# Token-ranking stage of the pre-norm linear-attention and mixture-of-depths kernel: row counts taken from the Vector engine's accumulator, and rank results moved to their own PSUM banks

A Trainium2 kernel in raw Bass, reviewed for correctness before it was run.

## The reference

~~~python
import numpy as np
import jax
import jax.numpy as jnp
def _softmax(x, axis=-1):
    return jax.nn.softmax(x, axis=axis)
def _gelu(x):
    return jax.nn.gelu(x, approximate=True)
def _silu(x):
    return jax.nn.silu(x)
def _sigmoid(x):
    return jax.nn.sigmoid(x)
def _layernorm(x, axis=-1, eps=1e-05):
    m = jnp.mean(x, axis=axis, keepdims=True)
    v = jnp.var(x, axis=axis, keepdims=True)
    return (x - m) / jnp.sqrt(v + eps)
def _scatter_add(tgt, idx, src, axis=0):
    return tgt.at[idx].add(src)
def _segment_sum(src, seg, n):
    return jax.ops.segment_sum(src, seg, n)
kernel_name = 'mk_seq_preln_d1_jaxref_r8_1e9da8'
def setup_inputs(seed: int=0):
    np.random.seed(seed)
    _w = jnp.asarray
    def _L0_attn_setup():
        import jax, jax.numpy as jnp
        import numpy as np
        B, S, D, H = (2, 256, 128, 16)
        DEPTH = D // H
        EPS = 1e-06
        def _split_heads(t):
            b, s, _ = t.shape
            return t.reshape(b, s, H, DEPTH).transpose(0, 2, 1, 3)
        key = jax.random.key(seed)
        ks = jax.random.split(key, 6)
        glorot = lambda k: jax.random.uniform(k, (D, D), jnp.float32, -1.0, 1.0) * np.sqrt(6.0 / (D + D))
        return {'x': jax.random.normal(ks[0], (B, S, D), jnp.float32), 'Wq': glorot(ks[1]), 'bq': jnp.zeros((D,), jnp.float32), 'Wk': glorot(ks[2]), 'bk': jnp.zeros((D,), jnp.float32), 'Wv': glorot(ks[3]), 'bv': jnp.zeros((D,), jnp.float32), 'Wo': glorot(ks[4]), 'bo': jnp.zeros((D,), jnp.float32), 'gamma': jnp.ones((D,), jnp.float32), 'beta': jnp.zeros((D,), jnp.float32)}
    _L0_attn_in = _L0_attn_setup()
    def _L0_ffn_setup():
        import jax, jax.numpy as jnp
        import numpy as np
        CAPACITY_RATIO = 0.75
        key = jax.random.key(seed)
        k1, k2, k3 = jax.random.split(key, 3)
        B, L, D = (4, 1024, 128)
        x = jax.random.normal(k1, (B, L, D), dtype=jnp.float32)
        w_router = jax.random.normal(k2, (D,), dtype=jnp.float32) * 0.02
        w_block = jax.random.normal(k3, (D, D), dtype=jnp.float32) * 0.02
        return {'x': x, 'w_router': w_router, 'w_block': w_block}
    _L0_ffn_in = _L0_ffn_setup()
    _d = {'L0_attn_x': _L0_attn_in['x'], 'L0_attn_Wq': _L0_attn_in['Wq'], 'L0_attn_bq': _L0_attn_in['bq'], 'L0_attn_Wk': _L0_attn_in['Wk'], 'L0_attn_bk': _L0_attn_in['bk'], 'L0_attn_Wv': _L0_attn_in['Wv'], 'L0_attn_bv': _L0_attn_in['bv'], 'L0_attn_Wo': _L0_attn_in['Wo'], 'L0_attn_bo': _L0_attn_in['bo'], 'L0_attn_gamma': _L0_attn_in['gamma'], 'L0_attn_beta': _L0_attn_in['beta'], 'L0_ffn_w_router': _L0_ffn_in['w_router'], 'L0_ffn_w_block': _L0_ffn_in['w_block']}
    _x0 = _d['L0_attn_x']
    _d['L0_attn_x'] = jax.random.normal(jax.random.fold_in(jax.random.key(seed), 1), (4, 1024, 128), dtype=_x0.dtype)
    del _x0
    return _d
def reference(L0_attn_x, L0_attn_Wq, L0_attn_bq, L0_attn_Wk, L0_attn_bk, L0_attn_Wv, L0_attn_bv, L0_attn_Wo, L0_attn_bo, L0_attn_gamma, L0_attn_beta, L0_ffn_w_router, L0_ffn_w_block):
    def _L0_attn_ref(x, Wq, bq, Wk, bk, Wv, bv, Wo, bo, gamma, beta):
        import jax, jax.numpy as jnp
        import numpy as np
        B, S, D, H = (2, 256, 128, 16)
        DEPTH = D // H
        EPS = 1e-06
        def _split_heads(t):
            b, s, _ = t.shape
            return t.reshape(b, s, H, DEPTH).transpose(0, 2, 1, 3)
        b, s, d = x.shape
        q = _split_heads(x @ Wq + bq)
        k = _split_heads(x @ Wk + bk)
        v = _split_heads(x @ Wv + bv)
        q = jax.nn.elu(q) + 1.0
        k = jax.nn.elu(k) + 1.0
        k = k / jnp.sqrt(jnp.sum(k * k, axis=-1, keepdims=True) + EPS)
        scores = jnp.einsum('bhqd,bhkd->bhqk', q, k)
        attn = jnp.einsum('bhqk,bhkd->bhqd', scores, v)
        attn = attn.transpose(0, 2, 1, 3).reshape(b, s, d)
        out = attn @ Wo + bo
        y = x + out
        mu = jnp.mean(y, axis=-1, keepdims=True)
        var = jnp.mean(jnp.square(y - mu), axis=-1, keepdims=True)
        return (y - mu) / jnp.sqrt(var + EPS) * gamma + beta
    def _L0_ffn_ref(x, w_router, w_block):
        import jax, jax.numpy as jnp
        import numpy as np
        CAPACITY_RATIO = 0.75
        B, L, D = x.shape
        k = max(1, int(L * CAPACITY_RATIO))
        scores = jnp.einsum('bld,d->bl', x, w_router)
        _, top_idx = jax.lax.top_k(scores, k)
        selected = jnp.take_along_axis(x, top_idx[:, :, None], axis=1)
        processed = jax.nn.gelu(jnp.einsum('bkd,de->bke', selected, w_block))
        batch_idx = jnp.arange(B)[:, None]
        out = x.at[batch_idx, top_idx].set(processed)
        return out
    x = L0_attn_x
    x = x + _L0_attn_ref(_layernorm(x, axis=-1), L0_attn_Wq, L0_attn_bq, L0_attn_Wk, L0_attn_bk, L0_attn_Wv, L0_attn_bv, L0_attn_Wo, L0_attn_bo, L0_attn_gamma, L0_attn_beta)
    x = x + _L0_ffn_ref(_layernorm(x, axis=-1), L0_ffn_w_router, L0_ffn_w_block)
    return x
_drawn_inputs = setup_inputs
def setup_inputs(seed=0):
    import zlib
    import numpy as np
    out = dict(_drawn_inputs(seed))
    spreads = {'L0_attn_bq': (0.0, 0.1),
     'L0_attn_bk': (0.0, 0.1),
     'L0_attn_bv': (0.0, 0.1),
     'L0_attn_bo': (0.0, 0.1),
     'L0_attn_gamma': (1.0, 0.2),
     'L0_attn_beta': (0.0, 0.1)}
    factors = {}
    for name, (base, spread) in spreads.items():
        noise = np.random.default_rng([zlib.crc32(name.encode()), seed]).standard_normal(out[name].shape)
        drawn = base * np.exp(spread * noise) if base else spread * noise
        out[name] = jnp.asarray(drawn.astype(out[name].dtype))
    for name, factor in factors.items():
        out[name] = (out[name] * factor).astype(out[name].dtype)
    return out
~~~

## The kernel before

This version passed the check below.

Parts that the change does not touch are left out, as marked.

~~~python
from contextlib import ExitStack
import concourse.bass as bass
from concourse import mybir
ALU = mybir.AluOpType
ACT = mybir.ActivationFunctionType
F32 = mybir.dt.float32
BF16 = mybir.dt.bfloat16
I32 = mybir.dt.int32
P = 128
HEADS, DEPTH = 16, 8
LN_EPS = 1e-5
ATTN_EPS = 1e-6
CAPACITY = 0.75
TH = 4
def preln_linear_attention_mod_ffn(nc, x, wq, bq, wk, bk, wv, bv, wo, bo, gamma, beta, w_router, w_block, out):
    B, L, D = x.shape
    assert D == P and HEADS * DEPTH == D and L % (2 * TH * P) == 0
    T = L // P
    U = B * T // TH
    HW = TH * P
    KEEP = max(1, int(L * CAPACITY))
    assert T == 2 * TH
    KRING = 6
    XL = 2
    Y_BANKS = (3, 3, 2, 5, 4, 3, 4, 3)
    early = [("equal", 0, 0, HW)] + [("le", J, P * J, HW) for J in range(TH)]
    late = [("equal", TH, HW, 2 * HW)] + [("le", J, max(P * J, HW), 2 * HW) for J in range(T)]
    PIECES = len(early) + len(late)
    x_v = x.rearrange("b (t p) d -> b p t d", p=P)
    out_v = out.rearrange("b (t p) d -> b p t d", p=P)
    with ExitStack() as ctx:
        def sb(name, shape, dt=F32):
            return ctx.enter_context(nc.sbuf_tensor(name, shape, dt))
        def sem(name):
            return ctx.enter_context(nc.semaphore(name))
        x_sb = sb("x_sb", [P, B * T, D])
        norm_sb = sb("norm_sb", [P, B * T, D])
        hT = sb("hT", [P, U, HW])
        qT = sb("qT", [P, U, HW])
        exp_q = sb("exp_q", [P, 2, HW])
        exp_k = sb("exp_k", [P, 2, HW])
        k_sb = sb("k_sb", [P, KRING, TH, D])
        k2_sb = sb("k2_sb", [P, 2, TH * HEADS, DEPTH])
# ... lines 44 to 47 left out
        k_tmp = sb("k_tmp", [P, T * HEADS])
        k_rnorm = sb("k_rnorm", [P, T * HEADS])
        v_sb = sb("v_sb", [P, KRING, TH, D])
        vk_sb = sb("vk_sb", [P, 2, P])
        M_sb = sb("M_sb", [P, B, P])
        yn_sb = sb("yn_sb", [P, 2, TH, D])
        h2T = sb("h2T", [P, 2, HW])
        g_sb = sb("g_sb", [P, B * T, D])
        s_col = sb("s_col", [P, B * T])
        s_row = sb("s_row", [P, B, T * P])
        beats = sb("beats", [P, 2, T, T * P], BF16)
        ties = sb("ties", [P, 2, T, P], BF16)
        rank_sb = sb("rank_sb", [P, 2, 2 * T])
        part_sums = sb("part_sums", [P, T * P], BF16)
        ident16 = sb("ident16", [P, P], BF16)
        ones16 = sb("ones16", [P, P], BF16)
        later_tiles = sb("later_tiles", [P, T], BF16)
        dropped = sb("dropped", [P, 2, T], I32)
        bn1 = sb("bn1", [P, B, T // 2, 6])
        bn2 = sb("bn2", [P, U + XL, T // 2, 6])
        r1 = sb("r1", [P, B, T])
        var1, root1, root1b = sb("var1", [P, B, T]), sb("root1", [P, B, T]), sb("root1b", [P, B, T])
        shift1 = sb("shift1", [P, B, T])
        r2 = sb("r2", [P, U + XL, T])
        shift2 = sb("shift2", [P, U + XL, T])
        var2 = sb("var2", [P, U + XL, T])
        minus_half = sb("minus_half", [P, 1])
# ... lines 75 to 79 left out
        minus1 = sb("minus1", [P, 1])
        ones_rows = sb("ones_rows", [P, HW], BF16)
        wq_sb = sb("wq_sb", [P, P])
        wkv_sb = sb("wkv_sb", [P, 2 * P])
# ... lines 84 to 91 left out
        bank = ctx.enter_context(nc.psum_tensor("bank", [P, 8, HW], F32))
        Q_BANK = 2
# ... lines 94 to 96 left out
        def z_ps():
            return bank[:, 6:8, 0:2 * (P + 1)].rearrange("p a (t c) -> p a t c", c=P + 1)
        x_in = [sem(f"x_in{b}") for b in range(2 * B)]
        wq_in, wkv_in, wo_in, wz_in = sem("wq_in"), sem("wkv_in"), sem("wo_in"), sem("wz_in")
        bias_in, gb_in = sem("bias_in"), sem("gb_in")
        out_stored = sem("out_stored")
        pool_chain = sem("pool_chain")
        dve_chain = sem("dve_chain")
        ident_set, lower_set, mask_set = sem("ident_set"), sem("lower_set"), sem("mask_set")
        dve_const, bias_set = sem("dve_const"), sem("bias_set")
        r1_done, h_done, h_done_act = sem("r1_done"), sem("h_done"), sem("h_done_act")
        t_fulls, t_frees = (sem("t0_full"), sem("t1_full")), (sem("t0_free"), sem("t1_free"))
        vk_full, vk_done = sem("vk_full"), sem("vk_done")
        q_full, expq_done, q_done = sem("q_full"), sem("expq_done"), sem("q_done")
        kv_full, expk_done, k_done, k2_done = sem("kv_full"), sem("expk_done"), sem("k_done"), sem("k2_done")
        rnorm_done, kn_done, v_done = sem("rnorm_done"), sem("kn_done"), sem("v_done")
        xb_done = sem("xb_done")
        var_done, root_done, lnv_done = sem("var_done"), sem("root_done"), sem("lnv_done")
        ssq_done, seed_done, ln_done = sem("ssq_done"), sem("seed_done"), sem("ln_done")
        rest_var, rest_root, later_set = sem("rest_var"), sem("rest_root"), sem("later_set")
        var2_done, root2_done = sem("var2_done"), sem("root2_done")
        y_full, r2_done, yn_done = sem("y_full"), sem("r2_done"), sem("yn_done")
        x1_done, h2_done = sem("x1_done"), sem("h2_done")
        z_full, gelu_done, s_col_done = sem("z_full"), sem("gelu_done"), sem("s_col_done")
        beats_done, ties_done = sem("beats_done"), sem("ties_done")
        dropped_done, merged, gelu_sums, norm_sums = sem("dropped_done"), sem("merged"), sem("gelu_sums"), sem("norm_sums")
        T_USES = (
            (("h", 0), ("h", 1), ("h", 2), ("h", 3), ("h", 4), ("h", 5), ("h", 6), ("h", 7), ("h2", 0),
             ("h2", 1), ("h2", 2), ("h2", 3), ("h2", 4), ("h2", 5), ("tb", 0), ("h2", 6), ("h2", 7), ("tb", 1),
             ("tb", 2), ("tb", 3),),
            (("M", 0), ("M", 1), ("M", 2), ("M", 3), ("s", 0), ("s", 1), ("s", 2), ("s", 3), ("ta", 0),
             ("s", 4), ("r", 0), ("s", 5), ("ta", 1), ("s", 6), ("r", 1), ("s", 7), ("ta", 2), ("r", 2),
             ("ta", 3), ("r", 3),))
        t_at = {use: at for uses in T_USES for at, use in enumerate(uses)}
        BANK_OF = {"h": 0, "h2": 0, "tb": 0, "M": 1, "s": 1, "ta": 1, "r": 1}
        def t_bank(use):
            return bank[:, BANK_OF[use[0]], :]
        def stats(bn, group):
            v = bn[:, group].rearrange("p g (e s) -> p (g e) s", s=3)
            return v[:, :, 1], v[:, :, 2]
        def pairs(ap, g):
            return ap[:, 2 * g:2 * g + 2, :].rearrange("p t d -> p d t")
        block = ctx.enter_context(nc.Block())
        @block.sync
        def _(sp):
            for u in range(U):
                b, a = u // 2, TH * (u % 2)
# ... lines 144 to 153 left out
            sp.wait_ge(out_stored, 16 * U)
        @block.gpsimd
        def _(pool):
            chain = [0]
            def link(ins):
                chain[0] += 1
                ins.then_inc(pool_chain, 1)
                pool.wait_ge(pool_chain, chain[0])
            for n, vec in enumerate((bq, bk, bv, bo)):
                pool.dma_start(bias_f[:, n * P:(n + 1) * P], vec.partition_broadcast(3)).then_inc(bias_in, 16)
            link(nc.gpsimd.memset(minus_half[:], -0.5))
            link(nc.gpsimd.memset(ident[:], 0.0))
            nc.gpsimd.affine_select(out=ident[:], in_=ident[:], compare_op=ALU.not_equal, fill=1.0, base=0,
                                    pattern=[[-1, P]], channel_multiplier=1).then_inc(ident_set, 1)
            link(nc.gpsimd.memset(minus_later[:], -1.0))
            nc.gpsimd.affine_select(out=minus_later[:], in_=minus_later[:], compare_op=ALU.is_ge, fill=0.0, base=-1,
                                    pattern=[[-1, 2]], channel_multiplier=1).then_inc(later_set, 1)
            def masks():
                for J in range(T):
                    nc.gpsimd.memset(later_tiles[:, J:J + 1], float(T - J))
                nc.gpsimd.memset(ones16[:], 1.0)
                link(nc.gpsimd.memset(ident16[:], 0.0))
                link(nc.gpsimd.affine_select(out=ident16[:], in_=ident16[:], compare_op=ALU.not_equal, fill=1.0, base=0,
                                             pattern=[[-1, P]], channel_multiplier=1))
                link(nc.gpsimd.memset(lower[:], 1.0))
                nc.gpsimd.affine_select(out=lower[:], in_=lower[:], compare_op=ALU.is_gt, fill=0.0, base=0,
                                        pattern=[[1, P]], channel_multiplier=-1).then_inc(lower_set, 1)
                link(nc.gpsimd.memset(head_mask[:], 1.0))
                link(nc.gpsimd.affine_select(out=head_mask[:], in_=head_mask[:], compare_op=ALU.is_ge, fill=0.0, base=0,
                                             pattern=[[-DEPTH, HEADS], [0, DEPTH]], channel_multiplier=1))
                nc.gpsimd.affine_select(out=head_mask[:], in_=head_mask[:], compare_op=ALU.is_ge, fill=0.0,
                                        base=DEPTH - 1, pattern=[[DEPTH, HEADS], [0, DEPTH]],
                                        channel_multiplier=-1).then_inc(mask_set, 1)
            def key_sums(u):
                s, b = u % 2, u // 2
                pool.wait_ge(k2_done, u + 1)
                k2 = k2_sb[:, s]
                o = k_ssq[:, b % 2, s * TH * HEADS:(s + 1) * TH * HEADS]
                link(nc.gpsimd.tensor_tensor(k_add4[:, s], k2[:, :, 0:4], k2[:, :, 4:8], ALU.add))
                link(nc.gpsimd.tensor_tensor(k_add2[:, s], k_add4[:, s, :, 0:2], k_add4[:, s, :, 2:4], ALU.add))
                if u % 2 == 0 and b >= 2:
                    pool.wait_ge(rnorm_done, b - 1)
                link(nc.gpsimd.tensor_tensor(o, k_add2[:, s, :, 0], k_add2[:, s, :, 1], ALU.add))
                nc.gpsimd.tensor_scalar(o, o, 1.0, ATTN_EPS, ALU.mult, ALU.add).then_inc(ssq_done, 1)
            def rest_of_x_roots():
                pool.wait_ge(rest_var, 1)
                nc.gpsimd.tensor_tensor(r1[:, 2:B], var1[:, 2:B], minus_half[:].unsqueeze(2).to_broadcast([P, B - 2, T]),
                                        ALU.pow).then_inc(rest_root, 1)
            def roots(s):
# ... lines 203 to 206 left out
            def add_beta(u):
                pool.wait_ge(h_done_act if u % 2 else h_done, u // 2 + 1)
                if u == 0:
                    pool.wait_ge(gb_in, 32)
                a = TH * u
                nc.gpsimd.tensor_tensor(x_sb[:, a:a + TH], x_sb[:, a:a + TH],
                                        beta_sb[:].unsqueeze(1).to_broadcast([P, TH, D]), ALU.add).then_inc(xb_done, 1)
            def residual(u):
                a = TH * u
                pool.wait_ge(yn_done, u + 1)
                link(nc.gpsimd.tensor_tensor(yn_sb[:, u % 2], yn_sb[:, u % 2],
                                             gamma_sb[:].unsqueeze(1).to_broadcast([P, TH, D]), ALU.mult))
                pool.wait_ge(xb_done, u + 1)
                nc.gpsimd.tensor_tensor(x_sb[:, a:a + TH], x_sb[:, a:a + TH], yn_sb[:, u % 2],
                                        ALU.add).then_inc(x1_done, 1)
            def gelu_sum(u):
                a = TH * u
                pool.wait_ge(gelu_done, u + 1)
                nc.gpsimd.tensor_tensor(g_sb[:, a:a + TH], g_sb[:, a:a + TH], x_sb[:, a:a + TH],
                                        ALU.add).then_inc(gelu_sums, 1)
            def norm_sum(u):
                a = TH * u
                pool.wait_ge(t_fulls[0], t_at["h2", u] + 1)
                nc.gpsimd.tensor_tensor(norm_sb[:, a:a + TH], norm_sb[:, a:a + TH], x_sb[:, a:a + TH],
                                        ALU.add).then_inc(norm_sums, 1)
            masks()
            rest_of_x_roots()
# ... lines 234 to 284 left out
        def _(act):
# ... lines 286 to 298 left out
            def copy_hT(u):
                act.wait_ge(t_fulls[BANK_OF["h"]], t_at["h", u] + 1)
                nc.scalar.copy(hT[:, u], t_bank(("h", u))).then_inc(t_frees[0], 1)
            def exp_q_half(u):
                act.wait_ge(q_full, u + 1)
# ... lines 304 to 315 left out
            def copy_v(u):
                act.wait_ge(k_done, u + 1)
                if u >= KRING:
                    act.wait_ge(vk_full, (u - KRING) // 2 + 1)
                nc.scalar.copy(v_sb[:, u % KRING], kv_ps(u)[:, :, P:2 * P]).then_inc(v_done, 1)
            def square_k(u):
                act.wait_ge(k_done, u + 1)
# ... lines 323 to 333 left out
            def copy_M(b):
                act.wait_ge(t_fulls[BANK_OF["M"]], t_at["M", b] + 1)
                nc.scalar.copy(M_sb[:, b], t_bank(("M", b))[:, P:2 * P]).then_inc(t_frees[1], 1)
            def y_norm(u):
                act.wait_ge(r2_done, u + 1)
                if u >= 2:
                    act.wait_ge(x1_done, u - 1)
                for t in range(TH):
                    last = nc.scalar.activation(yn_sb[:, u % 2, t], bank[:, Y_BANKS[u], t * P:(t + 1) * P],
                                                ACT.Identity, bias=shift2[:, u, t:t + 1], scale=r2[:, u, t:t + 1])
                last.then_inc(yn_done, 1)
            def normalise3(u):
                act.wait_ge(r2_done, u + XL + 1)
# ... lines 347 to 351 left out
            def copy_h2T(u):
                act.wait_ge(t_fulls[BANK_OF["h2"]], t_at["h2", u] + 1)
                if u >= 2:
                    act.wait_ge(z_full, u - 1)
                nc.scalar.copy(h2T[:, u % 2], t_bank(("h2", u))).then_inc(t_frees[0], 1)
            def gelu(u):
                act.wait_ge(z_full, u + 1)
                act.wait_ge(s_col_done, u + 1)
                nc.scalar.activation(g_sb[:, TH * u:TH * u + TH].rearrange("p (a t) d -> p a t d", a=2),
                                     z_ps()[:, :, :, 0:P], ACT.Gelu_apprx_tanh).then_inc(gelu_done, 1)
            def copy_s_row(u):
                act.wait_ge(t_fulls[BANK_OF["s"]], t_at["s", u] + 1)
                a = HW * (u % 2)
                nc.scalar.copy(s_row[:, u // 2, a:a + HW], t_bank(("s", u))).then_inc(t_frees[1], 1)
            def copy_sums(b, half):
                n, use = ((1, "ta"), (0, "tb"))[half]
                act.wait_ge(t_fulls[n], t_at[use, b] + 1)
                if b:
                    act.wait_ge(t_fulls[1], t_at["r", b - 1] + 1)
                nc.scalar.copy(part_sums[:, half * HW:(half + 1) * HW], t_bank((use, b))).then_inc(t_frees[n], 1)
            def copy_rank(b):
                act.wait_ge(t_fulls[BANK_OF["r"]], t_at["r", b] + 1)
                if b >= 2:
                    act.wait_ge(dropped_done, b - 1)
                nc.scalar.copy(rank_sb[:, b % 2], t_bank(("r", b))[:, 0:2 * T]).then_inc(t_frees[1], 1)
            for b in (0, 1):
                act.wait_ge(var_done, b + 1)
                nc.scalar.activation(root1b[:, b], var1[:, b], ACT.Ln).then_inc(lnv_done, 1)
                act.wait_ge(lnv_done, b + 1)
                nc.scalar.activation(root1[:, b], root1b[:, b], ACT.Exp, scale=-0.5).then_inc(root_done, 1)
                if b == 0:
                    normalise1(0)
                    copy_hT(0)
            exp_q_half(0)
            copy_hT(1)
            normalise1(1)
            copy_hT(2)
# ... lines 389 to 451 left out
            copy_h2T(3)
            gelu(2)
            normalise3(4)
            copy_s_row(1)
            y_norm(7)
            gelu(3)
            copy_s_row(2)
            copy_h2T(4)
            normalise3(5)
            copy_s_row(3)
            copy_h2T(5)
            normalise3(6)
            copy_sums(0, 0)
            gelu(4)
            copy_sums(0, 1)
            copy_s_row(4)
            copy_h2T(6)
            gelu(5)
            copy_rank(0)
            copy_s_row(5)
            normalise3(7)
            copy_sums(1, 0)
            copy_h2T(7)
            gelu(6)
            copy_s_row(6)
            copy_sums(1, 1)
            gelu(7)
            copy_rank(1)
            copy_s_row(7)
            copy_sums(2, 0)
            copy_sums(2, 1)
            copy_rank(2)
            copy_sums(3, 0)
            copy_sums(3, 1)
            copy_rank(3)
        @block.vector
        def _(dve):
            chain = [0]
            def link(ins):
                chain[0] += 1
                ins.then_inc(dve_chain, 1)
                dve.wait_ge(dve_chain, chain[0])
            nc.vector.memset(ones_rows[:], 1.0)
            nc.vector.memset(minus1[:], -1.0).then_inc(dve_const, 1)
            link(nc.vector.memset(bias_rows[:], 0.0))
            nc.vector.memset(eps1[:], LN_EPS)
            nc.vector.memset(eps2[:, 0:TH], ATTN_EPS)
            link(nc.vector.memset(eps2[:, TH:T], LN_EPS))
            BIAS_STEPS = 6
            def bn_x(b, g):
                if g % 2 == 0:
                    dve.wait_ge(x_in[2 * b + g // 2], 16)
                return nc.vector.bn_stats(bn1[:, b, g, :], pairs(x_sb, T // 2 * b + g))
            def rest_of_x_var():
                v = bn1[:, 2:B].rearrange("p b g (e s) -> p b (g e) s", s=3)
                nc.vector.scalar_tensor_tensor(out=var1[:, 2:B], in0=v[:, :, :, 2], scalar=1.0 / D, in1=eps1[:, 2:B],
                                               op0=ALU.mult, op1=ALU.add).then_inc(rest_var, 1)
            def rest_of_x_shift():
                v = bn1[:, 2:B].rearrange("p b g (e s) -> p b (g e) s", s=3)
                dve.wait_ge(rest_root, 1)
                nc.vector.scalar_tensor_tensor(out=shift1[:, 2:B], in0=v[:, :, :, 1], scalar=-1.0, in1=r1[:, 2:B],
                                               op0=ALU.mult, op1=ALU.mult).then_inc(r1_done, 1)
            def bias_step(n):
                if n == 0:
                    dve.wait_ge(bias_in, 16 * 4)
                    dve.wait_ge(later_set, 1)
                else:
                    dve.wait_ge(dve_chain, chain[0])
                if n == 0:
                    ins = nc.vector.tensor_scalar(bias_f[:, 0:2 * P], bias_f[:, 0:2 * P], 1.0, None, ALU.add)
                elif n == 5:
                    nc.vector.tensor_copy(bias_rows[0:3, :], bias_f[:]).then_inc(bias_set, 1)
# ... lines 524 to 532 left out
            def normalise1(b):
                dve.wait_ge(r1_done, min(b + 1, 3))
                mean, _ = stats(bn1, b)
                for t in range(TH):
# ... lines 537 to 539 left out
            def q_half(u):
                dve.wait_ge(expq_done, u + 1)
                nc.vector.scalar_tensor_tensor(out=qT[:, u], in0=exp_q[:, u % 2], scalar=1.0,
                                               in1=bank[:, Q_BANK, :], op0=ALU.min, op1=ALU.max).then_inc(q_done, 1)
            def k_half(u):
                dve.wait_ge(expk_done, u + 1)
                if u >= KRING:
                    dve.wait_ge(vk_full, (u - KRING) // 2 + 1)
                nc.vector.scalar_tensor_tensor(out=k_sb[:, u % KRING],
                                               in0=exp_k[:, u % 2].rearrange("p (t d) -> p t d", d=D), scalar=1.0,
                                               in1=kv_ps(u)[:, :, 0:P], op0=ALU.min, op1=ALU.max).then_inc(k_done, 1)
            def key_norms(b):
                dve.wait_ge(seed_done, b + 1)
                if b:
                    dve.wait_ge(kn_done, b)
                r, n = k_seed[:, b % 2], k_ssq[:, b % 2]
                link(nc.vector.tensor_tensor(k_tmp[:], r, r, ALU.mult))
                link(nc.vector.scalar_tensor_tensor(out=k_tmp[:], in0=k_tmp[:], scalar=-0.5, in1=n, op0=ALU.mult, op1=ALU.mult))
                nc.vector.scalar_tensor_tensor(out=k_rnorm[:], in0=k_tmp[:], scalar=1.5, in1=r, op0=ALU.add,
                                               op1=ALU.mult).then_inc(rnorm_done, 1)
                dve.wait_ge(rnorm_done, b + 1)
                a = 2 * b % KRING
                k = k_sb[:, a:a + 2].rearrange("p u t (h e) -> p (u t h) e", e=DEPTH)
                nc.vector.tensor_tensor(k, k, k_rnorm[:].unsqueeze(2).to_broadcast([P, T * HEADS, DEPTH]),
                                        ALU.mult).then_inc(kn_done, 1)
            def mask_vk(b):
                if b == 0:
                    dve.wait_ge(mask_set, 1)
                dve.wait_ge(vk_full, b + 1)
                nc.vector.tensor_tensor(vk_sb[:, b % 2], t_bank(("M", b))[:, 0:P], head_mask[:], ALU.mult).then_inc(vk_done, 1)
            def row_stats(s):
                if s < U:
                    dve.wait_ge(y_full, s + 1)
                    y = bank[:, Y_BANKS[s], :].rearrange("p (t d) -> p t d", d=D)
                    for g in range(TH // 2):
                        last = nc.vector.bn_stats(bn2[:, s, g, :], pairs(y, g))
                if s >= XL:
                    u = s - XL
                    dve.wait_ge(x1_done, u + 1)
                    for g in range(TH // 2):
                        last = nc.vector.bn_stats(bn2[:, s, TH // 2 + g, :], pairs(x_sb, TH // 2 * u + g))
                link(last)
                c0, c1 = 0 if s < U else TH, T if s >= XL else TH
                _, m2 = stats(bn2, s)
                nc.vector.scalar_tensor_tensor(out=var2[:, s, c0:c1], in0=m2[:, c0:c1], scalar=1.0 / D, in1=eps2[:, c0:c1],
                                               op0=ALU.mult, op1=ALU.add).then_inc(var2_done, 1)
            def shifts(s):
                c0, c1 = 0 if s < U else TH, T if s >= XL else TH
                mean, _ = stats(bn2, s)
                dve.wait_ge(root2_done, s + 1)
                nc.vector.scalar_tensor_tensor(out=shift2[:, s, c0:c1], in0=mean[:, c0:c1], scalar=-1.0, in1=r2[:, s, c0:c1],
                                               op0=ALU.mult, op1=ALU.mult).then_inc(r2_done, 1)
            def score_cols(u):
                dve.wait_ge(z_full, u + 1)
                nc.vector.tensor_copy(s_col[:, TH * u:TH * u + TH].rearrange("p (a t) -> p a t", a=2),
                                      z_ps()[:, :, :, P]).then_inc(s_col_done, 1)
            def compare(b, n):
                kind, J, c0, c1 = (early + late)[n]
                s = b % 2
                s_J = s_col[:, T * b:T * (b + 1)]
                if kind == "equal":
                    half = 2 * b + c0 // HW
                    dve.wait_ge(t_frees[1], t_at["s", half] + 1)
                    if b >= 2 and c0 == 0:
                        dve.wait_ge(t_fulls[1], t_at["r", b - 2] + 1)
                    if half == 0:
                        dve.wait_ge(lower_set, 1)
                    for I in range(J, J + TH):
                        last = nc.vector.scalar_tensor_tensor(out=ties[:, s, I], in0=s_row[:, b, I * P:(I + 1) * P],
                                                              scalar=s_J[:, I:I + 1], in1=lower[:], op0=ALU.is_equal, op1=ALU.mult)
                    last.then_inc(ties_done, 1)
                    return
                last = nc.vector.tensor_scalar(beats[:, s, J, c0:c1], s_row[:, b, c0:c1], s_J[:, J:J + 1], None,
                                               ALU.is_le)
                if c0 >= HW and J in (TH - 1, T - 1):
                    last.then_inc(beats_done, 1)
            def merge(b):
                dve.wait_ge(t_frees[BANK_OF["r"]], t_at["r", b] + 1)
                nc.vector.scalar_tensor_tensor(out=dropped[:, b % 2], in0=rank_sb[:, b % 2, T:2 * T], scalar=KEEP - 0.5,
                                               in1=rank_sb[:, b % 2, 0:T], op0=ALU.add, op1=ALU.is_lt).then_inc(dropped_done, 1)
                dve.wait_ge(dropped_done, b + 1)
                dve.wait_ge(gelu_sums, 2 * b + 2)
                dve.wait_ge(norm_sums, 2 * b + 2)
                for u in (2 * b, 2 * b + 1):
                    nc.vector.copy_predicated(g_sb[:, TH * u:TH * u + TH],
                                              dropped[:, b % 2, TH * (u % 2):TH * (u % 2) + TH].unsqueeze(2).to_broadcast([P, TH, D]),
                                              norm_sb[:, TH * u:TH * u + TH]).then_inc(merged, 1)
            def rstd_early(b):
                mean, m2 = stats(bn1, b)
                v, y, t = var1[:, b], root1[:, b], root1b[:, b]
                nc.vector.scalar_tensor_tensor(out=v, in0=m2, scalar=1.0 / D, in1=eps1[:, b], op0=ALU.mult,
                                               op1=ALU.add).then_inc(var_done, 1)
                dve.wait_ge(root_done, b + 1)
                link(nc.vector.tensor_tensor(t, y, y, ALU.mult))
                link(nc.vector.scalar_tensor_tensor(out=t, in0=t, scalar=-0.5, in1=v, op0=ALU.mult, op1=ALU.mult))
                link(nc.vector.scalar_tensor_tensor(out=r1[:, b], in0=t, scalar=1.5, in1=y, op0=ALU.add, op1=ALU.mult))
                nc.vector.scalar_tensor_tensor(out=shift1[:, b], in0=mean, scalar=-1.0, in1=r1[:, b], op0=ALU.mult,
                                               op1=ALU.mult).then_inc(r1_done, 1)
            for g in range(T // 2):
                last = bn_x(0, g)
            link(last)
            rstd_early(0)
            normalise1(0)
# ... lines 643 to 734 left out
        def _(pe):
            def take_t(use):
                if t_at[use] >= 1:
                    pe.wait_ge(t_frees[BANK_OF[use[0]]], t_at[use])
            def transpose_h(u):
                pe.wait_ge(h_done_act if u % 2 else h_done, u // 2 + 1)
                if u == 0:
                    pe.wait_ge(ident_set, 1)
                take_t(("h", u))
                for t in range(TH):
                    last = nc.tensor.transpose(t_bank(("h", u))[:, t * P:(t + 1) * P], norm_sb[:, TH * u + t], ident[:])
                last.then_inc(t_fulls[0], 1)
            def q_proj(u):
                pe.wait_ge(t_frees[BANK_OF["h"]], t_at["h", u] + 1)
                if u == 0:
                    pe.wait_ge(wq_in, 16)
# ... lines 751 to 754 left out
                if u == 0:
                    pe.wait_ge(bias_set, 1)
                    pe.wait_ge(dve_const, 1)
                nc.tensor.matmul(o, bias_rows[:, 0:P], ones_rows[:], start=False, stop=True).then_inc(q_full, 1)
            def kv_proj(u):
                pe.wait_ge(t_frees[BANK_OF["h"]], t_at["h", u] + 1)
                if u == 0:
                    pe.wait_ge(wkv_in, 32)
# ... lines 763 to 782 left out
            def attention_out(b):
                if b == 0:
                    pe.wait_ge(wo_in, 16)
                pe.wait_ge(vk_done, b + 1)
                nc.tensor.matmul(t_bank(("M", b))[:, P:2 * P], vk_sb[:, b % 2], wo_sb[:], start=True, stop=True).then_inc(t_fulls[1], 1)
            def y_half(u):
                b = u // 2
                pe.wait_ge(t_frees[BANK_OF["M"]], t_at["M", b] + 1)
                pe.wait_ge(q_done, u + 1)
                earlier = [w for w in range(u) if Y_BANKS[w] == Y_BANKS[u]]
                if earlier:
                    pe.wait_ge(yn_done, earlier[-1] + 1)
                elif Y_BANKS[u] == Q_BANK:
                    pe.wait_ge(q_done, U)
# ... lines 797 to 805 left out
            def transpose_h2(u):
                pe.wait_ge(h2_done, u + 1)
                take_t(("h2", u))
                for t in range(TH):
                    last = nc.tensor.transpose(t_bank(("h2", u))[:, t * P:(t + 1) * P], norm_sb[:, TH * u + t], ident[:])
                last.then_inc(t_fulls[0], 1)
            def z_half(u):
                pe.wait_ge(t_frees[BANK_OF["h2"]], t_at["h2", u] + 1)
                if u == 0:
                    pe.wait_ge(wz_in, 32)
# ... lines 816 to 819 left out
                for t in range(TH):
                    last = nc.tensor.matmul(z_ps()[:, t // 2, t % 2, :], h2T[:, u % 2, t * P:(t + 1) * P], wz_sb[:],
                                            start=True, stop=True)
                last.then_inc(z_full, 1)
            def score_rows(u):
                pe.wait_ge(s_col_done, u + 1)
                take_t(("s", u))
                for t in range(TH):
                    n = TH * u + t
                    last = nc.tensor.transpose(t_bank(("s", u))[:, t * P:(t + 1) * P],
                                               s_col[:, n:n + 1].to_broadcast([P, P]), ident[:])
                last.then_inc(t_fulls[1], 1)
            def row_sums(b, half):
                s, use = b % 2, ("ta", "tb")[half]
                if b == 0:
                    pe.wait_ge(mask_set, 1)
                pe.wait_ge(beats_done, 2 * b + half + 1)
                take_t((use, b))
                o = t_bank((use, b))
                for n in range(TH):
                    J = TH * half + n
                    for I in range(J, T):
                        last = nc.tensor.matmul(o[:, n * P:(n + 1) * P], beats[:, s, J, I * P:(I + 1) * P], ident16[:],
                                                start=(I == J), stop=(I == T - 1))
                last.then_inc(t_fulls[BANK_OF[use]], 1)
            def rank(b):
                s = b % 2
                pe.wait_ge(beats_done, 2 * b + 2)
                pe.wait_ge(ties_done, 2 * b + 2)
                take_t(("r", b))
                o = t_bank(("r", b))
                for i in range(T):
                    nc.tensor.matmul(o[:, i:i + 1], ones16[:], later_tiles[:, i:i + 1], start=True, stop=False)
                    for J in range(i):
                        nc.tensor.matmul(o[:, i:i + 1], beats[:, s, J, i * P:(i + 1) * P], ones16[:, 0:1],
                                         start=False, stop=False)
                    nc.tensor.matmul(o[:, i:i + 1], ties[:, s, i], ones16[:, 0:1], start=False, stop=True)
                pe.wait_ge(t_frees[0], t_at["tb", b] + 1)
                pe.wait_ge(t_frees[1], t_at["ta", b] + 1)
                for J in range(T):
                    last = nc.tensor.matmul(o[:, T + J:T + J + 1], part_sums[:, J * P:(J + 1) * P], ones16[:, 0:1],
                                            start=True, stop=True)
                last.then_inc(t_fulls[1], 1)
            transpose_h(0)
            q_proj(0)
            transpose_h(1)
            kv_proj(0)
            transpose_h(2)
            kv_proj(1)
            q_proj(1)
            transpose_h(3)
            kv_proj(2)
            kv_proj(3)
            transpose_h(4)
            q_proj(2)
# ... lines 875 to 905 left out
            score_rows(0)
            transpose_h2(2)
            y_half(7)
            z_half(2)
            score_rows(1)
            transpose_h2(3)
            z_half(3)
            score_rows(2)
            transpose_h2(4)
            score_rows(3)
            z_half(4)
            transpose_h2(5)
            row_sums(0, 0)
            row_sums(0, 1)
            score_rows(4)
            z_half(5)
            transpose_h2(6)
            rank(0)
            score_rows(5)
            z_half(6)
            row_sums(1, 0)
            transpose_h2(7)
            score_rows(6)
            row_sums(1, 1)
            z_half(7)
            rank(1)
            score_rows(7)
            row_sums(2, 0)
            row_sums(2, 1)
            rank(2)
            row_sums(3, 0)
            row_sums(3, 1)
            rank(3)
_INS = ['L0_attn_x', 'L0_attn_Wq', 'L0_attn_bq', 'L0_attn_Wk', 'L0_attn_bk', 'L0_attn_Wv', 'L0_attn_bv', 'L0_attn_Wo',
        'L0_attn_bo', 'L0_attn_gamma', 'L0_attn_beta', 'L0_ffn_w_router', 'L0_ffn_w_block']
_OUTS = [((4, 1024, 128), 'float32')]
def kernel(**inputs):
    import numpy as _np
    import concourse.bacc as _bacc
    from concourse import mybir as _mybir
    from concourse.bass_utils import run_bass_kernel_spmd as _run
    nc = _bacc.Bacc("TRN2", target_bir_lowering=False, num_devices=1)
    arrays, args = {}, []
    for name in _INS:
        a = _np.ascontiguousarray(inputs[name])
        arrays[f"in_{name}_dram"] = a
        args.append(nc.dram_tensor(f"in_{name}_dram", a.shape, _mybir.dt.from_np(a.dtype), kind="ExternalInput").ap())
    for i, (shape, dtype) in enumerate(_OUTS):
        dt = _mybir.dt.from_np(_np.dtype(dtype))
        args.append(nc.dram_tensor(f"out_{i}_dram", shape, dt, kind="ExternalOutput").ap())
    preln_linear_attention_mod_ffn(nc, *args)
    r = _run(nc, [arrays], core_ids=[0])
    got = tuple(r.results[0][f"out_{i}_dram"] for i in range(len(_OUTS)))
    return got[0]
~~~

## The change

The change shortens the rank computation that decides which tokens the router drops. Each comparison now also sums its row through `accum_out` into `le_count`, so the `row_sums` matmuls, the ScalarE copies of partial sums and ranks, and `ident16` go away. The rank matmuls write to PSUM banks 2 and 5, which are idle after the attention outputs. VectorE compares that PSUM result directly with `bar = le_count[0] + le_count[1] + KEEP - 0.5` to form `dropped`.

~~~diff
--- before.py
+++ after.py
@@ -56,11 +56,10 @@
         s_col = sb("s_col", [P, B * T])
         s_row = sb("s_row", [P, B, T * P])
         beats = sb("beats", [P, 2, T, T * P], BF16)
         ties = sb("ties", [P, 2, T, P], BF16)
-        rank_sb = sb("rank_sb", [P, 2, 2 * T])
-        part_sums = sb("part_sums", [P, T * P], BF16)
-        ident16 = sb("ident16", [P, P], BF16)
+        le_count = sb("le_count", [P, B, 2, T])
+        bar = sb("bar", [P, 2, T])
         ones16 = sb("ones16", [P, P], BF16)
         later_tiles = sb("later_tiles", [P, T], BF16)
         dropped = sb("dropped", [P, 2, T], I32)
         bn1 = sb("bn1", [P, B, T // 2, 6])
@@ -117,19 +116,19 @@
         var2_done, root2_done = sem("var2_done"), sem("root2_done")
         y_full, r2_done, yn_done = sem("y_full"), sem("r2_done"), sem("yn_done")
         x1_done, h2_done = sem("x1_done"), sem("h2_done")
         z_full, gelu_done, s_col_done = sem("z_full"), sem("gelu_done"), sem("s_col_done")
-        beats_done, ties_done = sem("beats_done"), sem("ties_done")
+        beats_done, ties_done, bar_done = sem("beats_done"), sem("ties_done"), sem("bar_done")
+        rank_full = sem("rank_full")
         dropped_done, merged, gelu_sums, norm_sums = sem("dropped_done"), sem("merged"), sem("gelu_sums"), sem("norm_sums")
         T_USES = (
             (("h", 0), ("h", 1), ("h", 2), ("h", 3), ("h", 4), ("h", 5), ("h", 6), ("h", 7), ("h2", 0),
-             ("h2", 1), ("h2", 2), ("h2", 3), ("h2", 4), ("h2", 5), ("tb", 0), ("h2", 6), ("h2", 7), ("tb", 1),
-             ("tb", 2), ("tb", 3),),
-            (("M", 0), ("M", 1), ("M", 2), ("M", 3), ("s", 0), ("s", 1), ("s", 2), ("s", 3), ("ta", 0),
-             ("s", 4), ("r", 0), ("s", 5), ("ta", 1), ("s", 6), ("r", 1), ("s", 7), ("ta", 2), ("r", 2),
-             ("ta", 3), ("r", 3),))
+             ("h2", 1), ("h2", 2), ("h2", 3), ("h2", 4), ("h2", 5), ("h2", 6), ("h2", 7),),
+            (("M", 0), ("M", 1), ("M", 2), ("M", 3), ("s", 0), ("s", 1), ("s", 2), ("s", 3),
+             ("s", 4), ("s", 5), ("s", 6), ("s", 7),))
         t_at = {use: at for uses in T_USES for at, use in enumerate(uses)}
-        BANK_OF = {"h": 0, "h2": 0, "tb": 0, "M": 1, "s": 1, "ta": 1, "r": 1}
+        BANK_OF = {"h": 0, "h2": 0, "M": 1, "s": 1}
+        R_BANKS = (2, 5)
         def t_bank(use):
             return bank[:, BANK_OF[use[0]], :]
         def stats(bn, group):
             v = bn[:, group].rearrange("p g (e s) -> p (g e) s", s=3)
@@ -171,11 +170,8 @@
             def masks():
                 for J in range(T):
                     nc.gpsimd.memset(later_tiles[:, J:J + 1], float(T - J))
                 nc.gpsimd.memset(ones16[:], 1.0)
-                link(nc.gpsimd.memset(ident16[:], 0.0))
-                link(nc.gpsimd.affine_select(out=ident16[:], in_=ident16[:], compare_op=ALU.not_equal, fill=1.0, base=0,
-                                             pattern=[[-1, P]], channel_multiplier=1))
                 link(nc.gpsimd.memset(lower[:], 1.0))
                 nc.gpsimd.affine_select(out=lower[:], in_=lower[:], compare_op=ALU.is_gt, fill=0.0, base=0,
                                         pattern=[[1, P]], channel_multiplier=-1).then_inc(lower_set, 1)
                 link(nc.gpsimd.memset(head_mask[:], 1.0))
@@ -362,19 +358,8 @@
             def copy_s_row(u):
                 act.wait_ge(t_fulls[BANK_OF["s"]], t_at["s", u] + 1)
                 a = HW * (u % 2)
                 nc.scalar.copy(s_row[:, u // 2, a:a + HW], t_bank(("s", u))).then_inc(t_frees[1], 1)
-            def copy_sums(b, half):
-                n, use = ((1, "ta"), (0, "tb"))[half]
-                act.wait_ge(t_fulls[n], t_at[use, b] + 1)
-                if b:
-                    act.wait_ge(t_fulls[1], t_at["r", b - 1] + 1)
-                nc.scalar.copy(part_sums[:, half * HW:(half + 1) * HW], t_bank((use, b))).then_inc(t_frees[n], 1)
-            def copy_rank(b):
-                act.wait_ge(t_fulls[BANK_OF["r"]], t_at["r", b] + 1)
-                if b >= 2:
-                    act.wait_ge(dropped_done, b - 1)
-                nc.scalar.copy(rank_sb[:, b % 2], t_bank(("r", b))[:, 0:2 * T]).then_inc(t_frees[1], 1)
             for b in (0, 1):
                 act.wait_ge(var_done, b + 1)
                 nc.scalar.activation(root1b[:, b], var1[:, b], ACT.Ln).then_inc(lnv_done, 1)
                 act.wait_ge(lnv_done, b + 1)
@@ -460,31 +445,19 @@
             normalise3(5)
             copy_s_row(3)
             copy_h2T(5)
             normalise3(6)
-            copy_sums(0, 0)
             gelu(4)
-            copy_sums(0, 1)
             copy_s_row(4)
             copy_h2T(6)
             gelu(5)
-            copy_rank(0)
             copy_s_row(5)
             normalise3(7)
-            copy_sums(1, 0)
             copy_h2T(7)
             gelu(6)
             copy_s_row(6)
-            copy_sums(1, 1)
             gelu(7)
-            copy_rank(1)
             copy_s_row(7)
-            copy_sums(2, 0)
-            copy_sums(2, 1)
-            copy_rank(2)
-            copy_sums(3, 0)
-            copy_sums(3, 1)
-            copy_rank(3)
         @block.vector
         def _(dve):
             chain = [0]
             def link(ins):
@@ -496,8 +469,9 @@
             link(nc.vector.memset(bias_rows[:], 0.0))
             nc.vector.memset(eps1[:], LN_EPS)
             nc.vector.memset(eps2[:, 0:TH], ATTN_EPS)
             link(nc.vector.memset(eps2[:, TH:T], LN_EPS))
+            nc.vector.memset(le_count[:], 0.0)
             BIAS_STEPS = 6
             def bn_x(b, g):
                 if g % 2 == 0:
                     dve.wait_ge(x_in[2 * b + g // 2], 16)
@@ -592,32 +566,38 @@
             def score_cols(u):
                 dve.wait_ge(z_full, u + 1)
                 nc.vector.tensor_copy(s_col[:, TH * u:TH * u + TH].rearrange("p (a t) -> p a t", a=2),
                                       z_ps()[:, :, :, P]).then_inc(s_col_done, 1)
+            def late_part(c0):
+                return 1 if c0 >= HW else 0
             def compare(b, n):
                 kind, J, c0, c1 = (early + late)[n]
                 s = b % 2
                 s_J = s_col[:, T * b:T * (b + 1)]
                 if kind == "equal":
                     half = 2 * b + c0 // HW
                     dve.wait_ge(t_frees[1], t_at["s", half] + 1)
                     if b >= 2 and c0 == 0:
-                        dve.wait_ge(t_fulls[1], t_at["r", b - 2] + 1)
+                        dve.wait_ge(rank_full, b - 1)
                     if half == 0:
                         dve.wait_ge(lower_set, 1)
                     for I in range(J, J + TH):
                         last = nc.vector.scalar_tensor_tensor(out=ties[:, s, I], in0=s_row[:, b, I * P:(I + 1) * P],
                                                               scalar=s_J[:, I:I + 1], in1=lower[:], op0=ALU.is_equal, op1=ALU.mult)
                     last.then_inc(ties_done, 1)
                     return
                 last = nc.vector.tensor_scalar(beats[:, s, J, c0:c1], s_row[:, b, c0:c1], s_J[:, J:J + 1], None,
-                                               ALU.is_le)
+                                               ALU.is_le, ALU.add, accum_out=le_count[:, b, late_part(c0), J:J + 1])
                 if c0 >= HW and J in (TH - 1, T - 1):
                     last.then_inc(beats_done, 1)
             def merge(b):
-                dve.wait_ge(t_frees[BANK_OF["r"]], t_at["r", b] + 1)
-                nc.vector.scalar_tensor_tensor(out=dropped[:, b % 2], in0=rank_sb[:, b % 2, T:2 * T], scalar=KEEP - 0.5,
-                                               in1=rank_sb[:, b % 2, 0:T], op0=ALU.add, op1=ALU.is_lt).then_inc(dropped_done, 1)
+                dve.wait_ge(beats_done, 2 * b + 2)
+                nc.vector.scalar_tensor_tensor(out=bar[:, b % 2], in0=le_count[:, b, 0], scalar=KEEP - 0.5,
+                                               in1=le_count[:, b, 1], op0=ALU.add, op1=ALU.add).then_inc(bar_done, 1)
+                dve.wait_ge(bar_done, b + 1)
+                dve.wait_ge(rank_full, b + 1)
+                nc.vector.tensor_tensor(dropped[:, b % 2], bank[:, R_BANKS[b % 2], 0:T], bar[:, b % 2],
+                                        ALU.is_gt).then_inc(dropped_done, 1)
                 dve.wait_ge(dropped_done, b + 1)
                 dve.wait_ge(gelu_sums, 2 * b + 2)
                 dve.wait_ge(norm_sums, 2 * b + 2)
                 for u in (2 * b, 2 * b + 1):
@@ -828,39 +808,26 @@
                     n = TH * u + t
                     last = nc.tensor.transpose(t_bank(("s", u))[:, t * P:(t + 1) * P],
                                                s_col[:, n:n + 1].to_broadcast([P, P]), ident[:])
                 last.then_inc(t_fulls[1], 1)
-            def row_sums(b, half):
-                s, use = b % 2, ("ta", "tb")[half]
-                if b == 0:
-                    pe.wait_ge(mask_set, 1)
-                pe.wait_ge(beats_done, 2 * b + half + 1)
-                take_t((use, b))
-                o = t_bank((use, b))
-                for n in range(TH):
-                    J = TH * half + n
-                    for I in range(J, T):
-                        last = nc.tensor.matmul(o[:, n * P:(n + 1) * P], beats[:, s, J, I * P:(I + 1) * P], ident16[:],
-                                                start=(I == J), stop=(I == T - 1))
-                last.then_inc(t_fulls[BANK_OF[use]], 1)
             def rank(b):
                 s = b % 2
                 pe.wait_ge(beats_done, 2 * b + 2)
                 pe.wait_ge(ties_done, 2 * b + 2)
-                take_t(("r", b))
-                o = t_bank(("r", b))
+                if b == 0:
+                    pe.wait_ge(mask_set, 1)
+                if b < 2:
+                    pe.wait_ge(yn_done, Y_BANKS.index(R_BANKS[b]) + 1)
+                else:
+                    pe.wait_ge(dropped_done, b - 1)
+                o = bank[:, R_BANKS[b % 2], :]
                 for i in range(T):
                     nc.tensor.matmul(o[:, i:i + 1], ones16[:], later_tiles[:, i:i + 1], start=True, stop=False)
                     for J in range(i):
                         nc.tensor.matmul(o[:, i:i + 1], beats[:, s, J, i * P:(i + 1) * P], ones16[:, 0:1],
                                          start=False, stop=False)
-                    nc.tensor.matmul(o[:, i:i + 1], ties[:, s, i], ones16[:, 0:1], start=False, stop=True)
-                pe.wait_ge(t_frees[0], t_at["tb", b] + 1)
-                pe.wait_ge(t_frees[1], t_at["ta", b] + 1)
-                for J in range(T):
-                    last = nc.tensor.matmul(o[:, T + J:T + J + 1], part_sums[:, J * P:(J + 1) * P], ones16[:, 0:1],
-                                            start=True, stop=True)
-                last.then_inc(t_fulls[1], 1)
+                    last = nc.tensor.matmul(o[:, i:i + 1], ties[:, s, i], ones16[:, 0:1], start=False, stop=True)
+                last.then_inc(rank_full, 1)
             transpose_h(0)
             q_proj(0)
             transpose_h(1)
             kv_proj(0)
@@ -914,28 +881,20 @@
             transpose_h2(4)
             score_rows(3)
             z_half(4)
             transpose_h2(5)
-            row_sums(0, 0)
-            row_sums(0, 1)
             score_rows(4)
             z_half(5)
             transpose_h2(6)
             rank(0)
             score_rows(5)
             z_half(6)
-            row_sums(1, 0)
             transpose_h2(7)
             score_rows(6)
-            row_sums(1, 1)
             z_half(7)
             rank(1)
             score_rows(7)
-            row_sums(2, 0)
-            row_sums(2, 1)
             rank(2)
-            row_sums(3, 0)
-            row_sums(3, 1)
             rank(3)
 _INS = ['L0_attn_x', 'L0_attn_Wq', 'L0_attn_bq', 'L0_attn_Wk', 'L0_attn_bk', 'L0_attn_Wv', 'L0_attn_bv', 'L0_attn_Wo',
         'L0_attn_bo', 'L0_attn_gamma', 'L0_attn_beta', 'L0_ffn_w_router', 'L0_ffn_w_block']
 _OUTS = [((4, 1024, 128), 'float32')]
~~~

## The check

The check is the build for the chip, then a run in the instruction-level simulator with its race detector on. The run must end, and the outputs must be finite and agree with the reference within bounds. The ways it can end:

A. it passes
B. a data race: two accesses to the same memory (SBUF, PSUM or DRAM) that nothing orders, a PSUM bank conflict among them
C. a semaphore race: a wait that different increments can meet, or an increment or clear that is not ordered with a wait and can change what the wait sees
D. deadlock or hang: instructions wait on each other for ever, whether the build finds the cycle, the simulator stops, or the run times out
E. NaN or inf turns up in an output or on the way
F. wrong values: finite, but they differ from the reference by more than the check allows
G. a read of memory that was never written or still holds another tile's data, or an access out of bounds
H. the build refuses the kernel: no space, an operand or instruction that the hardware rules do not allow, or a check of the builder such as low-precision accumulation
I. the chip stops the program with an error

## The review, before the run

**Algebra.** A token in tile J has rank = tokens of earlier tiles that are >= it + same-tile earlier ties + 128·(T−J) − le count.
- The matmuls still supply the first three terms. `ones16` against `later_tiles` gives 128·(T−i).
- The old test was `rowcount + KEEP - 0.5 < colcount`. The new one is `bank > bar`, the same inequality.
- All counts are integers or half-integers below 2048, so they are exact in fp32.

**`le_count` coverage.**
- Early pieces write part 0 for J=0..3, since c0 = 0..384. Late pieces write part 1 for J=0..7, since c0 >= 512.
- Part 0 for J=4..7 is never written by a comparison, and `nc.vector.memset(le_count[:], 0.0)` supplies it.
- Each slot is written once per b. Overwrite and accumulate semantics therefore give the same result.
- The memset has no increment, but `link(last)` after the first `bn_x` pieces waits for a later DVE instruction. The kernel already relies on this in-order completion for `ones_rows`.

**`le_count` to `bar` to `dropped`.**
- `beats_done` rises twice per b, at late J=3 and late J=7. `dve.wait_ge(beats_done, 2 * b + 2)` therefore covers the final accumulator write.
- `bar_done` is incremented once per merge and awaited at b+1.
- `bar` and `dropped` reuse slot b%2 on the same engine, with waits in between.

**Bank 2.**
- Q projections precede `y_half(2)`, which waits `q_done` at U.
- `Y_BANKS.index(2)+1` is 3, so `rank(0)` waits for `y_norm(2)`.
- The DVE read in `row_stats(2)` precedes that through `r2_done`.

**Bank 5.**
- The only Y user is u=3, and the wait is `yn_done >= 4`.
- The key/value use of these banks was already ordered before `y_half`. `z_ps` uses banks 6 and 7.

**Reuse of the rank banks.**
- `rank(2)` and `rank(3)` wait `dropped_done` 1 and 2, which follow the DVE reads of `rank(0)` and `rank(1)`.
- `merge(b)` waits `rank_full >= b+1`. While it reads one bank, PE can write only the other.

**`beats` and `ties` slots.** `compare(2)` waits `rank_full >= 1` and `compare(3)` waits 2. `rank` is now the only reader of `beats`. It reads only J < i, which the comparisons have written.

**Renumbered transpose bank uses.**
- Bank 0 is h 0–7 then h2 0–7, so `t_at["h2",6]` = 14 = 8 + 6 copies.
- Bank 1 is M 0–3 then s 0–7, so `score_rows(4)` waits 8.
- The program order shown for PE and ACT agrees, and the removed uses lose their producers and consumers together.

**Deadlock.**
- The new blocking waits are on PE at `rank` and on VectorE in `merge` and `compare`. `rank(0)` sits later than the old `row_sums(0, ·)`, which already required all of `compare(0)`.
- `rank(2)` needs `merge(0)`, which needs `rank(0)`. `rank(3)` needs `merge(1)`. Only `rank(3)` follows `rank(2)` on PE, so nothing circular forms.
- The unseen DVE order already had to place each merge after its comparisons.

**Written-bits.** Per the Trainium skill's PSUM page, `start=True` clears the bits of the bank, not its data. Column groups run one after another, so a finished column is not harmed.

**Operands and setup.**
- `dropped` takes one PSUM and one SBUF input with matching [P, T] shapes. The int32 mask output is as before.
- `mask_set` still covers `ones16` and `later_tiles`; its wait moved into `rank(0)`.
- SBUF use falls, and two semaphores are added.

**Least trusted place.** `tensor_scalar(..., None, ALU.is_le, ALU.add, accum_out=...)` depends on the builder taking op1 as the reduction with no second scalar. The accumulator target is fp32 and [P,1], with sums of at most 512. A refusal could come from the bf16 main output or the missing scalar, though the skill's VectorE pages describe a `tensor_scalar` form that writes its accumulator.

Chances: A 82%, B 4%, C 1%, D 3%, E 1%, F 3%, G 1%, H 5%, I 0%.

Forecast: A

## The result

The version passed the check. It also gave the right result on a Trainium2 chip.

## An earlier try

An earlier version of this change failed with a data race:

~~~text
RaceCondition: Single-core race (core 0)
READ(le_count) without proper synchronization with prior op WRITE(le_count) which is DVE instruction #196, but this READ is only synchronized with DVE instructions through #183.
Prior Instruction I-922 : DVE TensorScalarPtr out=[dt.bfloat16@beats_set:[[16384, 128], [1, 512]], dt.float32@le_count_set:[[32, 128], [1, 1]]] in=[dt.float32@s_row_set+2048:[[4096, 128], [1, 512]], dt.float32@s_col_set+16:[[32, 128], [1, 1]]] op0=AluOpType.is_le reverse0=False op1=AluOpType.add reverse1=False apply_transpose=False is_tensor_scalar_addr=False is_scalar_tensor_tensor=False is_tensor_tensor_scan=False negate_second_output=False 
Current Instruction I-935 : DVE TensorScalarPtr wait:S[beats_done]>=2 out=[dt.float32@bar_set:[[16, 128], [1, 8]]] in=[dt.float32@le_count_set:[[32, 128], [1, 8]], 767.5, dt.float32@le_count_set+8:[[32, 128], [1, 8]]] op0=AluOpType.add reverse0=False op1=AluOpType.add reverse1=False apply_transpose=False is_tensor_scalar_addr=False is_scalar_tensor_tensor=True is_tensor_tensor_scan=False negate_second_output=False  update:S[bar_done]++1
~~~

From that version to this one:

~~~diff
--- before.py
+++ after.py
@@ -51,19 +51,19 @@
         vk_sb = sb("vk_sb", [P, 2, P])
         M_sb = sb("M_sb", [P, B, P])
         yn_sb = sb("yn_sb", [P, 2, TH, D])
         h2T = sb("h2T", [P, 2, HW])
         g_sb = sb("g_sb", [P, B * T, D])
         s_col = sb("s_col", [P, B * T])
         s_row = sb("s_row", [P, B, T * P])
         beats = sb("beats", [P, 2, T, T * P], BF16)
         ties = sb("ties", [P, 2, T, P], BF16)
-        le_count = sb("le_count", [P, 2, 2, T])
+        le_count = sb("le_count", [P, B, 2, T])
         bar = sb("bar", [P, 2, T])
         ones16 = sb("ones16", [P, P], BF16)
         later_tiles = sb("later_tiles", [P, T], BF16)
         dropped = sb("dropped", [P, 2, T], I32)
         bn1 = sb("bn1", [P, B, T // 2, 6])
         bn2 = sb("bn2", [P, U + XL, T // 2, 6])
         r1 = sb("r1", [P, B, T])
         var1, root1, root1b = sb("var1", [P, B, T]), sb("root1", [P, B, T]), sb("root1b", [P, B, T])
         shift1 = sb("shift1", [P, B, T])
@@ -580,25 +580,25 @@
                         dve.wait_ge(rank_full, b - 1)
                     if half == 0:
                         dve.wait_ge(lower_set, 1)
                     for I in range(J, J + TH):
                         last = nc.vector.scalar_tensor_tensor(out=ties[:, s, I], in0=s_row[:, b, I * P:(I + 1) * P],
                                                               scalar=s_J[:, I:I + 1], in1=lower[:], op0=ALU.is_equal, op1=ALU.mult)
                     last.then_inc(ties_done, 1)
                     return
                 last = nc.vector.tensor_scalar(beats[:, s, J, c0:c1], s_row[:, b, c0:c1], s_J[:, J:J + 1], None,
-                                               ALU.is_le, ALU.add, accum_out=le_count[:, s, late_part(c0), J:J + 1])
+                                               ALU.is_le, ALU.add, accum_out=le_count[:, b, late_part(c0), J:J + 1])
                 if c0 >= HW and J in (TH - 1, T - 1):
                     last.then_inc(beats_done, 1)
             def merge(b):
                 dve.wait_ge(beats_done, 2 * b + 2)
-                nc.vector.scalar_tensor_tensor(out=bar[:, b % 2], in0=le_count[:, b % 2, 0], scalar=KEEP - 0.5,
-                                               in1=le_count[:, b % 2, 1], op0=ALU.add, op1=ALU.add).then_inc(bar_done, 1)
+                nc.vector.scalar_tensor_tensor(out=bar[:, b % 2], in0=le_count[:, b, 0], scalar=KEEP - 0.5,
+                                               in1=le_count[:, b, 1], op0=ALU.add, op1=ALU.add).then_inc(bar_done, 1)
                 dve.wait_ge(bar_done, b + 1)
                 dve.wait_ge(rank_full, b + 1)
                 nc.vector.tensor_tensor(dropped[:, b % 2], bank[:, R_BANKS[b % 2], 0:T], bar[:, b % 2],
                                         ALU.is_gt).then_inc(dropped_done, 1)
                 dve.wait_ge(dropped_done, b + 1)
                 dve.wait_ge(gelu_sums, 2 * b + 2)
                 dve.wait_ge(norm_sums, 2 * b + 2)
                 for u in (2 * b, 2 * b + 1):
                     nc.vector.copy_predicated(g_sb[:, TH * u:TH * u + TH],
~~~

## Why

**The place an earlier try decides: `le_count`.** The earlier try had `sb("le_count", [P, 2, 2, T])`, indexed by `b % 2`, and failed there.

The tool message can be counted out. The prior write reads `s_row_set+2048`. One batch takes T·P = 1024 elements, so this is b = 2 at c0 = 0. It also reads `s_col_set+16`, which is T·2, so J = 0. This is the early piece `("le", 0, 0, HW)` of `compare(2, ...)`, and it writes slot 0, part 0.

The current instruction waits `S[beats_done]>=2`. That is `2 * b + 2` with b = 0, so it is the `bar` instruction of `merge(0)`, and it also reads slot 0. On VectorE, then, that piece of `compare(2)` comes before `merge(0)` in code order. VectorE was synchronized with DVE instructions only through #183, while the write was #196.

Ordering alone would not have repaired this. A completed write would have put batch 2's count, alone or added, where `merge(0)` expects batch 0's alone. A wait in `compare(2)` for `merge(0)`'s `bar_done` would have stood ahead of its own producer on the same in-order engine and hung. Both outcomes are not run.

The version that passed has `sb("le_count", [P, B, 2, T])` and writes `accum_out=le_count[:, b, late_part(c0), J:J + 1]`. Batch 2 now writes elsewhere. The diff between the two tries changes only the slot count and these indices, so the early comparison still runs first and does no harm.

**From the counts to `bar`.** `dve.wait_ge(beats_done, 2 * b + 2)` is enough because `beats_done` rises only in late pieces at J = 3 and J = 7, twice per batch. J = 7 is the last entry of `early + late`; the calls themselves are in lines left out. The message's "through #183" shows that the detector takes a wait on a DVE increment to cover earlier DVE instructions, so the early pieces need no increment of their own.

**The unwritten corner.** Part 0 has comparisons only for J = 0 to 3. `nc.vector.memset(le_count[:], 0.0)` supplies J = 4 to 7. Without it `bar` would read memory that was never written; this is not run.

**`beats` and `ties`, two slots.** Their reader is `rank`, and `compare` waits `rank_full` at b − 1 from b = 2 on. That wait protects these buffers but never protected `le_count`, whose reader is `merge`.

**Banks 2 and 5.** `Y_BANKS.index(R_BANKS[b]) + 1` gives 3 and 4, so `rank(0)` and `rank(1)` wait until ScalarE has read the attention output there. `rank(2)` and `rank(3)` wait `dropped_done` at 1 and 2, after VectorE has read the bank. A single rank bank without such a wait would let a matmul meet that read.

**Progress.** `dropped_done` rises before `merge` waits on `gelu_sums` and `norm_sums`, so that wait of `rank(2)` does not itself depend on those. Where the rest of `compare(2)` stands on VectorE is in lines left out.

**Numbers.** The test `bank > bar` is the old inequality. The counts are small integers, and KEEP − 0.5 is 767.5, as the message prints.

**Not settled.** No run shows whether `accum_out` adds to or replaces its target. With zeroed slots written once, both give the same result. Whether the kernel became faster is not shown.

## On a chip

A simulator pass leaves open whether the accumulator output is visible to the next reader on silicon, since the Trainium skill's VectorE page treats such an op as two instructions and reports stale same-engine reads without a semaphore. The result states that this version also gave the right result on a Trainium2 chip; nothing shown says how many runs or inputs that covers.

## The review in hindsight

The forecast was right. The step "`dve.wait_ge(beats_done, 2 * b + 2)` therefore covers the final accumulator write" and the waits for banks 2 and 5 were read correctly, but the same waits stood in the try that failed, so they do not by themselves account for the pass.

There is one real gap. The review wrote "Each slot is written once per b" and used it only to argue that overwriting and accumulating agree. It never said that the first free dimension of `le_count` is B rather than 2, which is what keeps `compare(2)` away from batch 0's counts.

Its other remark, "The unseen DVE order already had to place each merge after its comparisons", is true but looks only backwards. The danger lay forwards: a later batch's comparisons may come before this batch's merge.

The printed code hinted at it. `compare` for b = 2 waits only on `t_frees[1]` and `rank_full`, and `merge(0)` raises neither, so nothing in `compare` holds it behind the read of `le_count` there. Asking why `le_count` has B slots while `beats`, `bar` and `dropped` have two would have closed the suspicion properly.

## What to carry to other kernels

When a producer gains a second output, find that output's own last reader: a wait that frees the first output's slot for reuse need not cover the second. Count slots against the engine's real code order, because software pipelining can put batch b+2's writes ahead of batch b's read on the same in-order engine. In that case a wait on the later read cannot be met, so the cure is more slots or a new order. On VectorE, code order alone does not make a written value safe to read, as the stale reads named under On a chip show.
